# A change to a kernel

A Trainium2 kernel in raw Bass. Each change is traced through the code before it is run; then its result is given, and at the end why.

## The inputs

The reference program's inputs, by name, type and shape:

~~~text
x: float32 [2, 1024, 256]
ctx_768: float32 [2, 77, 192]
L0_xattn_Wq: float32 [256, 1024]
L0_xattn_Wk: float32 [192, 1024]
L0_xattn_Wv: float32 [192, 1024]
L0_xattn_Wo: float32 [1024, 256]
L0_xattn_bo: float32 [256]
L0_ffn_Ws1: float32 [256, 128]
L0_ffn_Ws2: float32 [128, 256]
L0_ffn_W1: float32 [8, 256, 128]
L0_ffn_W2: float32 [8, 128, 256]
L0_ffn_Wr: float32 [256, 8]
~~~

## The kernel

This version passes the check below. Parts that the changes do not touch are left out, as marked.

~~~python
from contextlib import ExitStack
import concourse.bass as bass
from concourse import mybir
from concourse.alu_op_type import AluOpType as ALU
F32 = mybir.dt.float32
F32R = mybir.dt.float32r
I32 = mybir.dt.int32
ACT = mybir.ActivationFunctionType
X = mybir.AxisListType.X
P = 128
# ... lines 11 to 24 stand in the diff
    KC = -(-HK // P)
# ... lines 26 to 38 stand in the diff
    HO = LO + P
    assert PB == 512 and HO + P == 1024
    with ExitStack() as ctx:
        def sb(name, shape, dt=F32):
            return ctx.enter_context(nc.sbuf_tensor(name, shape, dt))
        def psum(name, shape):
# ... lines 45 to 59 stand in the diff
        u_lo = sb("u_lo", [P, B, KC, D], F32R)
        bo_sb = sb("bo_sb", [P, D])
        wsr_sb = sb("wsr_sb", [P, DCH, NL])
        wsr_c = sb("wsr_c", [P, DCH, NL])
        ws2_sb = sb("ws2_sb", [P, D])
        ws2_hi = sb("ws2_hi", [P, D], F32R)
# ... lines 66 to 74 stand in the diff
        x_sb = sb("x_sb", [P, TILES, D])
        xt_sb = sb("xt_sb", [P, DCH, B, TQ])
# ... lines 77 to 84 stand in the diff
        probs = sb("probs", [P, 2, KC * P])
        pt_hi = sb("pt_hi", [P, KC * P + P], F32R)
        pt_lo = sb("pt_lo", [P, KC * P + P], F32R)
        g_sb = sb("g_sb", [P, D])
# ... lines 89 to 118 left out
        xn = x_sb[:, 0, :]
        xnt = x_sb[:, 1, :].rearrange("p (c n) -> p c n", c=DCH)
        hr = xt_flat[:, 0:E * P].rearrange("p (e n) -> p e n", e=E)
        s_ps = psum("s_ps", [P, 4, 512])
        g_ps = psum("g_ps", [P, 1024])
        o_ps = psum("o_ps", [P, 512])
        f_ps = psum("f_ps", [P, 512])
# ... lines 126 to 133 stand in the diff
        x_in = [sem(f"x_in{i}") for i in range(4)]
        y_out = sem("y_out")
        w12_in = sem("w12_in")
        const_ready = sem("const_ready")
        fill_ready = sem("fill_ready")
        wmean_ready = sem("wmean_ready")
        ws2hi_ready, ws2lo_ready = sem("ws2hi_ready"), sem("ws2lo_ready")
# ... lines 141 to 148 stand in the diff
        ahi_ready = sem("ahi_ready")
        alo_ready = sem("alo_ready")
        wsr_ready = sem("wsr_ready")
        u_ready = [sem(f"u_ready{b}") for b in range(B)]
        uhi_ready = [sem(f"uhi_ready{b}") for b in range(B)]
        ulo_ready = [sem(f"ulo_ready{b}") for b in range(B)]
        ulast_ready = sem("ulast_ready")
        ulasthi_ready = sem("ulasthi_ready")
        ulastlo_ready = sem("ulastlo_ready")
        bn1_done, mv1_done, var1_done = sem("bn1_done"), sem("mv1_done"), sem("var1_done")
        rstd1_done = sem("rstd1_done")
# ... lines 160 to 162 left out
        exp_done = sem("exp_done")
# ... lines 164 to 192 left out
        def hidden_units(t):
            return o_ps[:, 0:P] if isinstance(t, int) and t == TILES - 1 else f_ps[:, D:D + FE]
        x_rows = x.rearrange("b (n p) d -> p n b d", p=P)
        out_rows = out.rearrange("b (n p) d -> p n b d", p=P)
        xt_rows = x_t.rearrange("(c p) (b n) -> p c b n", p=P, b=B)
        y_pairs = y_sb[:, :, :].rearrange("p (n b) d -> p n b d", b=B)
        x_pairs = x_sb[:, :, :].rearrange("p (n b) d -> p n b d", b=B)
        NB = TQ // P
        GB = NB // 4
        def pairs(eng, first, last, step):
            with eng.Fori(first // 2, last // 2) as j:
                for par in range(2):
                    step(2 * j + par, par)
# ... lines 206 to 221 stand in the diff
            def load_x_t(i):
                for c in range(DCH):
                    sp.dma_start(xt_sb[:, c, :, i * GB * P:(i + 1) * GB * P],
                                 xt_rows[:, c, :, i * GB * P:(i + 1) * GB * P]).then_inc(xt_in[i], 16)
            def load_x(i):
# ... lines 227 to 234 stand in the diff
            sp.dma_start(ws2_sb[:, :], ws2).then_inc(ws2_in, 16)
            for i in range(1, 4):
                load_x_t(i)
                load_x(i)
            def keep_x1(k):
                sp.wait_ge(x1_ready, 2 * k + 2)
                sp.dma_start(x1_sb[:, bass.ds(2 * k, 2), :], x1_tr[:, :, :]).then_inc(x1_kept, 16)
            def store(k):
                sp.wait_ge(y_ready, 2 * k + 2)
                sp.dma_start(out_rows[:, k, :, :], y_sb[:, bass.ds(2 * k, 2), :]).then_inc(y_out, 16)
            keep_x1(0)
            with sp.Fori(1, NB) as k:
                keep_x1(k)
                store(k - 1)
            for b in range(B):
                sp.wait_ge(y_ready, 2 * (NB - 1) + b + 1)
                sp.dma_start(out_rows[:, NB - 1, b, :], y_sb[:, 2 * (NB - 1) + b, :]).then_inc(y_out, 16)
            sp.wait_ge(y_out, 16 * (NB + 1))
            sp.wait_ge(gs, GATE_STEPS)
            any_open = sp.value_load(flag[0:1, 0:1], min_val=0, max_val=1)
            with sp.If(any_open > 0):
                sp.dma_start(w1_sb[:, :, :, :].rearrange("p e c f -> p (e c) f"),
                             w1.rearrange("e (c p) f -> p (e c) f", p=P)).then_inc(w12_in, 16)
                sp.dma_start(w2_sb[:, :, :], w2.rearrange("e p d -> p e d")).then_inc(w12_in, 16)
                with sp.Fori(0, NB) as k:
                    sp.wait_ge(r_acc, 2 * k + 2)
                    sp.dma_start(out_rows[:, k, :, :], y_sb[:, bass.ds(2 * k, 2), :]).then_inc(r_out, 16)
                sp.wait_ge(r_out, 16 * NB)
# ... lines 263 to 283 stand in the diff
                    mm.then_inc(a_ready, 1)
            def three(out_ap, hi, lo, rhs_hi, rhs_lo, first, last):
# ... lines 286 to 307 stand in the diff
                for half, c in parts:
                    if isinstance(t, int) and t == 0 and c == 0:
                        pe.wait_ge(alo_ready, (half + 1) * H // 2)
                    cols = slice(half * HALF, (half + 1) * HALF)
                    mm = three(s_ps[:, 2 * par + half, 0:HALF], xt_hi[:, par, c, :], xt_lo[:, par, c, :],
                               a_hi[:, c, par, cols], a_lo[:, c, par, cols], c == 0, c == DCH - 1)
                if parts[-1] == (1, 1):
                    mm.then_inc(s_ready, 1)
            def transposes(t, par):
                if live(t, TILES):
                    pe.wait_ge(probs_ready, 2 * t + 1)
                    for c in range(KC):
                        if (c + 1) * P > HALF and c * P <= HALF:
                            pe.wait_ge(probs_ready, 2 * t + 2)
                        to = pt_bank(t, par, c) if c < KC - 1 else g_ps[:, LO:LO + P]
                        mm = pe.transpose(to, probs[:, par, c * P:(c + 1) * P], ident[:, :])
                        if c == KC - 2 or (late(t) and c == 1):
                            mm.then_inc(pt_done, 1)
                if live(t - 2, TILES):
                    pe.wait_ge(h2_ready, t - 1)
                    mm = pe.transpose(g_ps[:, HO:HO + P], h2[:, par, :], ident[:, :])
                return mm
            def transposes_x1(t, par, mm):
                if live(t - 1, TILES):
                    pe.wait_ge(x1_ready, t)
                    for c in range(DCH):
                        mm = pe.transpose(g_ps[:, XO + c * P:XO + (c + 1) * P],
                                          x1_tr[:, 1 - par, c * P:(c + 1) * P], ident[:, :])
                mm.then_inc(g_done, 1)
            def ffn_rows(t):
                pe.wait_ge(ptlo_last, t + 1)
                return three(f_ps[:, 0:D], pt_hi[:, KC * P:], pt_lo[:, KC * P:], ws2_hi[:, :], ws2_lo[:, :], True, True)
            def ffn(t, par):
                pe.wait_ge(g_ready, t)
                if not isinstance(t, int) or t >= 2:
                    pe.wait_ge(logits_done, t - 1)
                if not isinstance(t, int) or t >= 3:
                    pe.wait_ge(y_ready, t - 2)
                for c in range(DCH):
                    mm = pe.matmul(f_ps[:, D:D + NL], g_sb[:, c * P:(c + 1) * P], wsr_c[:, c, :],
                                   start=c == 0, stop=c == DCH - 1)
                if live(t - 2, TILES):
                    mm = ffn_rows(t)
# ... lines 351 to 360 stand in the diff
                        pe.wait_ge(ptlo_ready, pt_count(t, 1))
                    if c == KC - 1:
                        pe.wait_ge(ptlo_last, t + 1)
                    k = slice(0, P if c < KC - 1 else KLAST)
                    mm = three(o_ps[:, 0:D], pt_hi[k, c * P:(c + 1) * P], pt_lo[k, c * P:(c + 1) * P],
                               u_hi[k, par, c, :], u_lo[k, par, c, :], c == 0, c == KC - 1)
                mm.then_inc(o_ready, 1)
            def step(t, par):
                mm = transposes(t, par)
                if live(t + 2, TILES) and live(t - 1, TILES):
                    scores(t + 2, par, ((0, 0),))
                    transposes_x1(t, par, mm)
                    scores(t + 2, par, ((0, 1), (1, 0), (1, 1)))
                else:
                    transposes_x1(t, par, mm)
                    if live(t + 2, TILES):
                        scores(t + 2, par)
                if live(t - 1, TILES):
                    ffn(t, par)
                attention(t, par)
            pe.wait_ge(fill_ready, 1)
            for _ in range(WARM_UP):
# ... lines 383 to 410 stand in the diff
            pairs(pe, 2, TILES - 2, step)
            def turned_hidden(to, x1_t):
                for c in range(DCH):
                    mm = pe.matmul(to, wsr_c[:, c, 0:FE], x1_t[:, c * P:(c + 1) * P], start=c == 0, stop=c == DCH - 1)
                mm.then_inc(f_ready, 1)
            def late_logits(t, x1_t):
                for c in range(DCH):
                    mm = pe.matmul(s_ps[:, 2 * (t % 2) + 1, 0:E], x1_t[:, c * P:(c + 1) * P], wsr_c[:, c, FE:NL],
                                   start=c == 0, stop=c == DCH - 1)
                mm.then_inc(last_logits, 1)
            def late_rows(t):
                pe.wait_ge(h2_ready, t + 1)
                pe.matmul(s_ps[:, 2 * (t % 2), 0:D], h2[:, t % 2, :], ws2_sb[:, :], start=True, stop=True).then_inc(last_ready, 1)
# ... lines 424 to 441 left out
            pe.matmul(o_ps[0:1, 0:1], gate_any[:, 0:1], mean_of[:, 0:1], start=True, stop=True).then_inc(gs, 1)
            pe.wait_ge(gs, GATE_STEPS)
            any_open = pe.value_load(flag[0:1, 0:1], min_val=0, max_val=1)
            with pe.If(any_open > 0):
                pe.wait_ge(w12_in, 32)
                with pe.Fori(0, TILES) as t:
                    pe.wait_ge(r_x, t + 1)
                    for c in range(DCH):
                        mm = pe.transpose(g_ps[:, c * P:(c + 1) * P], xn[:, c * P:(c + 1) * P], ident[:, :])
                    mm.then_inc(r_xt, 1)
                    pe.wait_ge(r_xtc, t + 1)
                    for e in range(E):
                        for c in range(DCH):
                            mm = pe.matmul(s_ps[:, e // 4, (e % 4) * P:(e % 4 + 1) * P], w1_sb[:, e, c, :], xnt[:, c, :],
                                           start=c == 0, stop=c == DCH - 1)
                    mm.then_inc(r_h, 1)
                    pe.wait_ge(r_hc, t + 1)
                    for e in range(E):
                        mm = pe.matmul(routed_banks[e // 2][:, (e % 2) * D:(e % 2 + 1) * D], hr[:, e, :], w2_sb[:, e, :],
                                       start=True, stop=True)
                    mm.then_inc(r_y, 1)
        @block.scalar
        def _(act):
            def copy_transposes(t, par):
                if late(t) and t < TILES:
                    for pair in range(2):
                        act.wait_ge(pt_done, pt_count(t, pair))
                        act.activation(pt_hi[:, 2 * pair * P:2 * (pair + 1) * P], (g_ps[:, 0:2 * P], s_ps[:, 2 * par, 0:2 * P])[pair],
                                       ACT.Copy).then_inc(pthi_ready, 1)
                elif live(t, TILES):
                    act.wait_ge(pt_done, t + 1)
                    act.activation(pt_hi[:, 0:PB], g_ps[:, 0:PB], ACT.Copy).then_inc(pthi_ready, 1)
                act.wait_ge(g_done, t + 1)
                if isinstance(t, int) and t == TILES:
                    act.activation(g_last[:, :], g_ps[:, XO:XO + D], ACT.Copy).then_inc(g_ready, 1)
                elif live(t - 1, TILES):
                    act.activation(g_sb[:, :], g_ps[:, XO:XO + D], ACT.Copy).then_inc(g_ready, 1)
                if live(t, TILES):
                    n = last_columns(t)
                    act.activation(pt_hi[:, PB:PB + n], g_ps[:, LO:LO + n], ACT.Copy).then_inc(pthi_last, 1)
            def exps(t, par, half):
# ... lines 483 to 489 left out
                e.then_inc(exp_done, 1)
# ... lines 491 to 493 left out
            def step(t, par):
                copy_transposes(t, par)
                if live(t + 1, TILES):
                    exps(t + 1, 1 - par, 1)
                if live(t - 1, TILES):
                    relu(t - 1, 1 - par)
                if live(t + 2, TILES):
                    exps(t + 2, par, 0)
            def hi_of_u(b, i, bank):
                act.wait_ge(u_ready[b], i + 1)
                act.activation(u_hi[:, b, 2 * i:2 * i + 2, :].rearrange("p c d -> p (c d)"), bank[:, :], ACT.Copy).then_inc(uhi_ready[b], 1)
            for g in range(H // 2):
# ... lines 506 to 539 stand in the diff
            for t in range(TILES - 2, TILES + 1):
                step(t, t % 2)
            act.wait_ge(gs, 3)
            act.activation(gap_e[:, :], gap_s[:, :], ACT.Exp).then_inc(gs, 1)
            act.wait_ge(gs, GATE_STEPS)
            any_open = act.value_load(flag[0:1, 0:1], min_val=0, max_val=1)
            with act.If(any_open > 0):
                with act.Fori(0, TILES) as t:
                    act.wait_ge(r_xt, t + 1)
                    act.activation(xnt, g_ps[:, 0:D].rearrange("p (c n) -> p c n", c=DCH), ACT.Copy).then_inc(r_xtc, 1)
# ... lines 550 to 554 left out
        def _(pool):
            def turned_x(t, par):
                if isinstance(t, int) and t % (2 * GB) == 0:
                    pool.wait_ge(xt_in[t // (2 * GB)], 32)
                if not isinstance(t, int) or t >= 2:
                    pool.wait_ge(s_ready, t - 1)
                src = xt_sb[:, :, par, bass.ds((t // 2) * P if isinstance(t, int) else block_col(t, par), P)]
                if isinstance(t, int) and t < 2:
                    pool.tensor_copy(xt_hi[:, par, :, :], src).then_inc(xthi_first, 1)
                    pool.wait_ge(xthi_first, t + 1)
                else:
                    pool.tensor_copy(xt_hi[:, par, :, :], src).then_inc(xthi_done, 1)
                    wait_apart(pool, xthi_done, t - 1)
                pool.tensor_tensor(xt_lo[:, par, :, :], src, xt_hi[:, par, :, :].bitcast(F32), ALU.subtract).then_inc(xt_ready, 1)
# ... lines 569 to 577 stand in the diff
                hs = slice(half * H // 2, (half + 1) * H // 2)
                pool.tensor_tensor(rows, rows, recip[:, par, hs].unsqueeze(2).broadcast_to([P, H // 2, TK]),
                                   ALU.mult).then_inc(probs_ready, 1)
            def step(t, par):
                normalise(t, par, 0)
                if isinstance(t, int) and t == 0:
                    normalise(t, par, 1)
                    turned_x(t + 2, par)
                else:
                    if live(t + 2, TILES):
                        turned_x(t + 2, par)
                    normalise(t, par, 1)
                pool.tensor_tensor(xb_sb[:, par, :], x_sb[:, t, :], bo_sb[:, :], ALU.add).then_inc(xb_ready, 1)
            pool.memset(ident[:, :], 0.0).then_inc(const_ready, 1)
            pool.memset(pow_neg[:, :], -0.5).then_inc(const_ready, 1)
            pool.memset(pow_pos[:, :], 0.5).then_inc(const_ready, 1)
            pool.wait_ge(const_ready, 3)
            pool.affine_select(out=ident[:, :], in_=ident[:, :], compare_op=ALU.not_equal, fill=1.0, base=0,
# ... lines 596 to 607 stand in the diff
            pool.wait_ge(bo_in, 16)
            pool.wait_ge(x_in[0], 32)
            step(0, 0)
            for i in range(1, 4):
# ... lines 612 to 622 stand in the diff
                pool.wait_ge(rvar2_done, done)
# ... lines 624 to 645 stand in the diff
            def aggregate_x1(t, par):
                wait_apart(dve, bn2_done, t + 1)
                dve.bn_aggr(mv2[:, par, :], bn2[:, par, :]).then_inc(mv2_done, 1)
            def variance_x1(t, par):
                dve.wait_ge(mv2_done, t + 1)
                dve.tensor_scalar(var2[:, par:par + 1], mv2[:, par, 1:2], EPS, None, ALU.add).then_inc(var2_done, 1)
            def rvar_x1(t, par):
                dve.wait_ge(var2_done, t + 1)
                dve.reciprocal(rvar2[:, bass.ds(t, 1)], var2[:, par:par + 1]).then_inc(rvar2_done, 1)
# ... lines 655 to 659 left out
            def neg_maxima(t, par):
                if isinstance(t, int) and t == 0:
                    dve.wait_ge(rstd1_done, 1)
# ... lines 663 to 665 left out
            def reciprocals(t, par, half):
                dve.wait_ge(exp_done, 2 * t + half + 1)
                hs = slice(half * H // 2, (half + 1) * H // 2)
                dve.reciprocal(recip[:, par, hs], sums[:, par, hs]).then_inc(recip_ready, 1)
            def lo_of_transposes(t, par):
                if late(t):
                    for pair in range(2):
                        at = slice(2 * pair * P, 2 * (pair + 1) * P)
                        dve.wait_ge(pthi_ready, pt_count(t, pair))
                        dve.tensor_tensor(pt_lo[:, at], (g_ps[:, 0:2 * P], s_ps[:, 2 * par, 0:2 * P])[pair], pt_hi[:, at].bitcast(F32),
                                          ALU.subtract).then_inc(ptlo_ready, 1)
                    return
                dve.wait_ge(pthi_ready, t + 1)
                dve.tensor_tensor(pt_lo[:, 0:PB], g_ps[:, 0:PB], pt_hi[:, 0:PB].bitcast(F32),
                                  ALU.subtract).then_inc(ptlo_ready, 1)
            def lo_of_last(t, par):
                dve.wait_ge(pthi_last, t + 1)
                n = last_columns(t)
                dve.tensor_tensor(pt_lo[:, PB:PB + n], g_ps[:, LO:LO + n], pt_hi[:, PB:PB + n].bitcast(F32),
                                  ALU.subtract).then_inc(ptlo_last, 1)
            def attended(t, par):
# ... lines 687 to 690 left out
                dve.tensor_tensor(x1_tr[:, par, :], o_ps[:, 0:D], xb_sb[:, par, :], ALU.add).then_inc(x1_ready, 1)
# ... lines 692 to 694 left out
            def top_logits(t, par):
                if late(t):
                    dve.wait_ge(last_logits, t - LAST + 1)
                    rows = s_ps[:, 2 * par + 1, 0:E]
                else:
                    wait_apart(dve, f_ready, t + 1)
                    rows = f_ps[:, D + FE:D + NL]
                dve.max(top8[:, par, :], rows).then_inc(top_done, 1)
                dve.tensor_copy(logits[:, t, :], rows).then_inc(logits_done, 1)
            def logit_gap(t, par):
                dve.wait_ge(top_done, t + 1)
                dve.tensor_scalar(gap[:, bass.ds(t, 1)], top8[:, par, 1:2], top8[:, par, 0:1], None, ALU.subtract).then_inc(gap_done, 1)
            def result(t, par):
                if late(t):
                    dve.wait_ge(last_ready, t - LAST + 1)
                    rows = s_ps[:, 2 * par, 0:D]
                    x1_rows = x1_tr[:, par, :]
                else:
                    dve.wait_ge(f_ready, t + 2)
                    rows = f_ps[:, 0:D]
                    dve.wait_ge(x1_kept, 8 * (t - par) + 16)
                    x1_rows = x1_sb[:, t, :]
# ... lines 717 to 734 stand in the diff
                    top_logits(t - 1, 1 - par)
                attended(t, par)
                if live(t - 1, TILES):
                    logit_gap(t - 1, 1 - par)
                if live(t - 2, TILES):
                    result(t - 2, par)
                reciprocals(t + 2, par, 0)
            def lo_of_u(b, i, bank):
                dve.wait_ge(uhi_ready[b], i + 1)
                at = (slice(None), b, slice(2 * i, 2 * i + 2), slice(None))
# ... lines 745 to 752 stand in the diff
                dve.wait_ge(wq_in[i], 16)
                dve.tensor_reduce(wq_mean[:, 0, hs], wqt_sb[:, hs, :], X, ALU.add).then_inc(wqs, 1)
                dve.wait_ge(wqs, 2 * i + 1)
                dve.tensor_scalar(wq_mean[:, 1, hs], wq_mean[:, 0, hs], 1.0 / D, None, ALU.mult).then_inc(wqs, 1)
# ... lines 757 to 769 stand in the diff
                dve.tensor_tensor(a_lo[at], a_banks[h][:, 0:DCH * BK].rearrange("p (c b k) -> p c b k", c=DCH, b=B),
                                  a_hi[at].bitcast(F32), ALU.subtract).then_inc(alo_ready, 1)
# ... lines 772 to 810 stand in the diff
                par = t % 2
                lo_of_transposes(t, par)
                if t > LAST:
# ... lines 814 to 841 left out
            dve.tensor_scalar(gap_d[:, :], gap_e[:, :], 1.0, None, ALU.add).then_inc(gs, 1)
# ... lines 843 to 847 left out
            dve.tensor_scalar(flag[:, :], o_ps[0:1, 0:1], 0.0, None, ALU.is_gt).then_inc(gs, 1)
            dve.wait_ge(gs, GATE_STEPS)
            any_open = dve.value_load(flag[0:1, 0:1], min_val=0, max_val=1)
            with dve.If(any_open > 0):
                dve.wait_ge(x1_kept, 16 * NB)
                with dve.Fori(0, TILES) as t:
                    dve.bn_stats(r_bn[:, :], x1_sb[:, t, :]).then_inc(r_dve, 1)
# ... lines 855 to 858 left out
                    dve.bn_aggr(r_mv[:, :], r_bn[:, :]).then_inc(r_dve, 1)
                    dve.wait_ge(r_dve, 11 * t + 4)
                    dve.tensor_scalar(xn, x1_sb[:, t, :], r_mv[:, 0:1], rstd2[:, bass.ds(t, 1)],
                                      ALU.subtract, ALU.mult).then_inc(r_x, 1)
# ... lines 863 to 865 left out
                    for e in range(E):
                        acc = dve.scalar_tensor_tensor(
                            out=y_sb[:, t, :], in0=routed_banks[e // 2][:, (e % 2) * D:(e % 2 + 1) * D],
                            scalar=gate_e[:, e:e + 1], in1=y_sb[:, t, :], op0=ALU.mult, op1=ALU.add)
# ... lines 870 to 873 left out
    return nc
def kernel(x, ctx_768, L0_xattn_Wq, L0_xattn_Wk, L0_xattn_Wv, L0_xattn_Wo, L0_xattn_bo,
           L0_ffn_Ws1, L0_ffn_Ws2, L0_ffn_W1, L0_ffn_W2, L0_ffn_Wr):
# ... lines 877 to 890 stand in the diff
    nc = bacc.Bacc("TRN2", target_bir_lowering=False, num_devices=1)
    ins = [nc.dram_tensor(name, a.shape, mybir.dt.from_np(a.dtype), kind="ExternalInput").ap() for name, a in arrays.items()]
    out = nc.dram_tensor("out", x.shape, mybir.dt.from_np(x.dtype), kind="ExternalOutput").ap()
    program(nc, *ins, out)
    result = run_bass_kernel_spmd(nc, [arrays], core_ids=[0])
    return result.results[0]["out"]
~~~

## The check

Each version is built for the chip and then run in the instruction-level simulator with its race detector on. The run must end, and the outputs must be finite and agree with the reference within bounds. A version can fail by a data race, a semaphore race, a deadlock, NaN or inf, wrong values, a read of memory that it has not written, or a refusal by the build. The simulator fills memory that was never written with NaN and refuses most reads of bytes that still belong to an earlier tile.

## Change 1, to the kernel above

~~~diff
--- before.py
+++ after.py
@@ -11,14 +11,14 @@
 EPS = 1e-5
 def live(t, tiles):
     return not isinstance(t, int) or 0 <= t < tiles
-def program(nc, x, x_t, ctx_t, wq_t, wk, wv, wo, bo, ws1, ws2, w1, w2, wr, out):
+def program(nc, x, x_t, ctx_p, wq_t, wk_p, wv_p, wo, bo, ws1, ws2, w1, w2, wr, out):
     B, TQ, D = x.shape
-    TK = ctx_t.shape[1] // B
-    DC = ctx_t.shape[0]
-    H = wk.shape[1] // P
+    TK = ctx_p.shape[2] // B
+    H = wo.shape[0] // P
+    HG = H // 2
+    WB = wk_p.shape[2] // P
     E, _, FE = w1.shape
     DCH = D // P
-    CP = DC // 2
     BK = B * TK
     HK = H * TK
     HALF = H // 2 * TK
@@ -26,13 +26,13 @@
     KLAST = HK - (KC - 1) * P
     TILES = B * TQ // P
     TG = TILES // 4
-    STATS = ((0, 2), (2, 2 * TG), (2 * TG, 3 * TG), (3 * TG, TILES))
     NL = FE + E
     SCALE2 = float(P) ** -0.5
     assert B == 2 and FE == P and TILES % 4 == 0 and HALF <= 512 and KC == 5 and DCH == 2
     GATE_STEPS = 9
-    WARM_UP = 7
-    WK_PARTS = ((0, H // 4), (H // 4, H // 2), (H // 2, H))
+    WARM_UP = 9
+    HALFP = P // 2
+    assert WB == HG + 2 and HG == 4
     PB = (KC - 1) * P
     XO = PB
     LO = XO + D
@@ -45,15 +45,13 @@
             return ctx.enter_context(nc.psum_tensor(name, shape, F32))
         def sem(name):
             return ctx.enter_context(nc.semaphore(name))
-        ctx_sb = sb("ctx_sb", [CP, 2, BK])
+        ctx_sb = sb("ctx_sb", [P, 2, BK])
         wqt_sb = sb("wqt_sb", [P, H, D])
         wq_mean = sb("wq_mean", [P, 2, H])
         wo_sb = sb("wo_sb", [P, H, D])
         kt_sb = sb("kt_sb", [P, H, BK])
-        vt_hi = sb("vt_hi", [P, B, H * (P + TK) + P], F32R)
-        vt_lo = sb("vt_lo", [P, B, H * (P + TK) + P], F32R)
-        wo_hi = sb("wo_hi", [P, H, D], F32R)
-        wo_lo = sb("wo_lo", [P, H, D], F32R)
+        vt_sb = sb("vt_sb", [P, H, BK])
+        ut_sb = sb("ut_sb", [P, DCH, B, HK])
         a_hi = sb("a_hi", [P, DCH, B, HK], F32R)
         a_lo = sb("a_lo", [P, DCH, B, HK], F32R)
         u_hi = sb("u_hi", [P, B, KC, D], F32R)
@@ -66,9 +64,9 @@
         ws2_lo = sb("ws2_lo", [P, D], F32R)
         ident = sb("ident", [P, P])
         mean_of = sb("mean_of", [P, P])
-        pow_neg = sb("pow_neg", [P, 2 * TG])
-        bn1 = sb("bn1", [P, TILES, 6])
-        mv1 = sb("mv1", [P, TILES, 2])
+        pow_neg = sb("pow_neg", [P, 2])
+        bn1 = sb("bn1", [P, 2, 6])
+        mv1 = sb("mv1", [P, 2, 2])
         var1 = sb("var1", [P, TILES])
         rstd1 = sb("rstd1", [P, TILES])
         pow_pos = sb("pow_pos", [P, TILES])
@@ -77,8 +75,8 @@
         xb_sb = sb("xb_sb", [P, 2, D])
         x1_sb = sb("x1_sb", [P, TILES, D])
         assert TILES == 2 * H and H * D == 2 * H * P
-        wk_sb = x1_sb[0:CP, 0:H, :].rearrange("p (c e) d -> p c (e d)", c=2)
-        wv_sb = x1_sb[0:CP, H:2 * H, :].rearrange("p (c e) d -> p c (e d)", c=2)
+        wk_sb = sb("wk_sb", [P, 2, WB, P])
+        wv_sb = sb("wv_sb", [P, 2, WB, P])
         y_sb = sb("y_sb", [P, TILES, D])
         xt_hi = sb("xt_hi", [P, 2, DCH, P], F32R)
         xt_lo = sb("xt_lo", [P, 2, DCH, P], F32R)
@@ -126,8 +124,9 @@
         routed_banks = [s_ps[:, 2, :], s_ps[:, 3, :], o_ps[:, :], f_ps[:, :]]
         a_banks = [s_ps[:, i, :] for i in range(4)] + [g_ps[:, 0:512], g_ps[:, 512:1024], o_ps[:, :], f_ps[:, :]]
         once_banks = [g_ps[:, 0:512], g_ps[:, 512:1024], o_ps[:, :], f_ps[:, :]]
-        ctx_in, wsr_in, wv_in, wo_in, bo_in = (sem(n) for n in ("ctx_in", "wsr_in", "wv_in", "wo_in", "bo_in"))
-        wk_in = {heads[0]: sem(f"wk_in{heads[0]}") for heads in WK_PARTS}
+        ctx_in, wsr_in, wo_in, bo_in = (sem(n) for n in ("ctx_in", "wsr_in", "wo_in", "bo_in"))
+        wk_in = [sem(f"wk_in{i}") for i in range(2)]
+        wv_in = [sem(f"wv_in{i}") for i in range(2)]
         ws2_in = sem("ws2_in")
         wq_in = [sem(f"wq_in{i}") for i in range(2)]
         xt_in = [sem(f"xt_in{i}") for i in range(4)]
@@ -141,8 +140,9 @@
         kt_ready = sem("kt_ready")
         kt_copied = sem("kt_copied")
         vt_ready = sem("vt_ready")
-        vthi_ready, vtlo_ready = sem("vthi_ready"), sem("vtlo_ready")
-        wohi_ready, wolo_ready = sem("wohi_ready"), sem("wolo_ready")
+        vt_copied = sem("vt_copied")
+        ut_ready = sem("ut_ready")
+        ut_copied = sem("ut_copied")
         wqs = sem("wqs")
         wq_ready = sem("wq_ready")
         a_ready = sem("a_ready")
@@ -206,16 +206,14 @@
         def wait_apart(eng, semaphore, count):
             eng.wait_ge(const_ready, 4)
             eng.wait_ge(semaphore, count)
-        def vt_heads(vt):
-            return vt[:, :, 0:H * (P + TK)].rearrange("p b (h n) -> p h b n", h=H)
         block = ctx.enter_context(nc.Block())
         @block.sync
         def _(sp):
-            sp.dma_start(ctx_sb[:, :, :], ctx_t.rearrange("(c p) n -> p c n", p=CP)).then_inc(ctx_in, 16)
-            for heads in WK_PARTS:
-                cols = slice(heads[0] * P, heads[1] * P)
-                sp.dma_start(wk_sb[:, :, cols], wk.rearrange("(c p) n -> p c n", p=CP)[:, :, cols]).then_inc(wk_in[heads[0]], 16)
-            sp.dma_start(wv_sb[:, :, :], wv.rearrange("(c p) n -> p c n", p=CP)).then_inc(wv_in, 16)
+            sp.dma_start(ctx_sb[:, :, :], ctx_p).then_inc(ctx_in, 16)
+            for i in range(2):
+                sp.dma_start(wk_sb[:, i, :, :].rearrange("p e c -> p (e c)"), wk_p[:, i, :]).then_inc(wk_in[i], 16)
+            for i in range(2):
+                sp.dma_start(wv_sb[:, i, :, :].rearrange("p e c -> p (e c)"), wv_p[:, i, :]).then_inc(wv_in[i], 16)
             for i in range(2):
                 sp.dma_start(wqt_sb[:, i * H // 2:(i + 1) * H // 2, :],
                              wq_t.rearrange("(h p) d -> p h d", p=P)[:, i * H // 2:(i + 1) * H // 2, :]).then_inc(wq_in[i], 16)
@@ -227,8 +225,8 @@
                 for b in range(B):
                     sp.dma_start(x_pairs[:, i * GB:(i + 1) * GB, b, :], x_rows[:, i * GB:(i + 1) * GB, b, :]).then_inc(x_in[i], 16)
             load_x_t(0)
+            load_x(0)
             sp.dma_start(wo_sb[:, :, :], wo.rearrange("(h p) d -> p h d", p=P)).then_inc(wo_in, 16)
-            load_x(0)
             sp.dma_start(wsr_sb[:, :, 0:FE], ws1.rearrange("(c p) f -> p c f", p=P)).then_inc(wsr_in, 16)
             sp.dma_start(wsr_sb[:, :, FE:NL], wr.rearrange("(c p) e -> p c e", p=P)).then_inc(wsr_in, 16)
             sp.dma_start(bo_sb[:, :], bo.rearrange("(a d) -> a d", a=1).broadcast_to([P, D])).then_inc(bo_in, 16)
@@ -263,21 +261,27 @@
         @block.tensor
         def _(pe):
             def context_rows(w, w_in, banks, ready):
-                for g in range(H // 2):
-                    if 2 * g in w_in:
-                        pe.wait_ge(w_in[2 * g], 16)
-                    for h in (2 * g, 2 * g + 1):
-                        for c in range(2):
-                            mm = pe.matmul(banks[g][:, (h % 2) * BK:(h % 2 + 1) * BK], w[:, c, h * P:(h + 1) * P],
-                                           ctx_sb[:, c, :], start=c == 0, stop=c == 1)
-                    mm.then_inc(ready, 1)
+                for i in range(2):
+                    pe.wait_ge(w_in[i], 16)
+                    for j in range(HG):
+                        h = HG * i + j
+                        pe.matmul(banks[h // 2][:, (h % 2) * BK:(h % 2 + 1) * BK], w[:, i, j, :], ctx_sb[:, 0, :],
+                                  start=h % 2 == 0, stop=False)
+                    for j in range(2):
+                        for half in range(2):
+                            h = HG * i + 2 * half + j
+                            rows = slice(half * HALFP, (half + 1) * HALFP)
+                            mm = pe.matmul(banks[h // 2][:, j * BK:(j + 1) * BK], w[rows, i, HG + j, :],
+                                           ctx_sb[rows, 1, :], start=False, stop=j == 1)
+                            if j == 1:
+                                mm.then_inc(ready, 1)
             def make_a():
                 for h in range(H):
                     pe.wait_ge(wq_ready, h // (H // 2) + 1)
                     if h < 4:
                         pe.wait_ge(kt_copied, h + 1)
                     else:
-                        pe.wait_ge(vtlo_ready, h - 3)
+                        pe.wait_ge(vt_copied, h - 3)
                     for c in range(DCH):
                         mm = pe.matmul(a_banks[h][:, c * BK:(c + 1) * BK], wqt_sb[:, h, c * P:(c + 1) * P],
                                        kt_sb[:, h, :], start=True, stop=True)
@@ -286,22 +290,30 @@
                 pe.matmul(out_ap, hi, rhs_hi, start=first, stop=False)
                 pe.matmul(out_ap, lo, rhs_hi, start=False, stop=False)
                 return pe.matmul(out_ap, hi, rhs_lo, start=False, stop=last)
+            def make_ut():
+                for h in range(H):
+                    if h == 0:
+                        pe.wait_ge(wo_in, 16)
+                        pe.wait_ge(vt_copied, H // 2)
+                    pe.wait_ge(alo_ready, H // 2 + h + 1) if h < H // 2 else pe.wait_ge(ut_copied, h - H // 2 + 1)
+                    for c in range(DCH):
+                        mm = pe.matmul(once_banks[h % 4][:, c * BK:(c + 1) * BK], wo_sb[:, h, c * P:(c + 1) * P],
+                                       vt_sb[:, h, :], start=True, stop=True)
+                    mm.then_inc(ut_ready, 1)
             def u_chunk(b, c, to):
                 rows = P if c < KC - 1 else KLAST
-                heads = [h for h in range(H) if h * TK < c * P + rows and (h + 1) * TK > c * P]
-                for h in heads:
-                    if b == 0:
-                        pe.wait_ge(wolo_ready, h // 2 + 1)
-                    at = slice((c + h + 1) * P, (c + h + 1) * P + rows)
-                    mm = three(to[0:rows, :], vt_hi[:, b, at], vt_lo[:, b, at], wo_hi[:, h, :], wo_lo[:, h, :],
-                               h == heads[0], h == heads[-1])
+                for d in range(DCH):
+                    mm = pe.transpose(to[0:rows, d * P:(d + 1) * P], ut_sb[:, d, b, c * P:c * P + rows], ident[:, :])
                 return mm
             def make_u(b, i, bank):
+                pe.wait_ge(ut_copied, -(-(2 * i + 2) * P // TK))
                 for c in (2 * i, 2 * i + 1):
                     mm = u_chunk(b, c, bank[:, (c % 2) * D:(c % 2 + 1) * D])
                 mm.then_inc(u_ready[b], 1)
             def scores(t, par, parts=((0, 0), (0, 1), (1, 0), (1, 1))):
                 if parts[0] == (0, 0):
+                    if isinstance(t, int) and t == 2:
+                        pe.wait_ge(ulastlo_ready, 1)
                     pe.wait_ge(xt_ready, t + 1)
                     if not isinstance(t, int) or t >= 2:
                         pe.wait_ge(exp_done, 2 * t - 2)
@@ -351,10 +363,9 @@
                 mm.then_inc(f_ready, 1)
             def attention(t, par):
                 if isinstance(t, int) and t < 2:
-                    pe.wait_ge(ulo_ready[t], 2)
-                    if t == 0:
-                        pe.wait_ge(ulo_ready[1], 2)
-                        pe.wait_ge(ulastlo_ready, 1)
+                    for b in range(B):
+                        pe.wait_ge(ulo_ready[b], 2)
+                    pe.wait_ge(ulastlo_ready, 1)
                 pe.wait_ge(ptlo_ready, pt_count(t, 0))
                 for c in range(KC):
                     if c == 2 and late(t):
@@ -383,28 +394,28 @@
                 pe.matmul(f_ps[:, 0:P], mean_of[:, :], mean_of[:, :], start=True, stop=True)
             pe.wait_ge(ctx_in, 16)
             context_rows(wk_sb, wk_in, [s_ps[:, g, :] for g in range(4)], kt_ready)
-            context_rows(wv_sb, {0: wv_in}, once_banks, vt_ready)
+            context_rows(wv_sb, wv_in, once_banks, vt_ready)
             make_a()
             scores(0, 0, ((0, 0), (0, 1)))
             pe.wait_ge(wsr_in, 32)
-            pe.wait_ge(fill_ready, 4)
             for c in range(DCH):
                 mm = pe.matmul(s_ps[:, 2, 0:NL], mean_of[:, :], wsr_sb[:, c, :], start=c == 0, stop=c == DCH - 1)
             mm.then_inc(wmean_ready, 1)
             scores(0, 0, ((1, 0), (1, 1)))
             pe.wait_ge(wsr_ready, 1)
             scores(1, 1)
-            make_u(0, 0, g_ps[:, 0:512])
-            make_u(0, 1, g_ps[:, 512:1024])
+            make_ut()
+            pe.wait_ge(const_ready, 4)
+            for i in range(2):
+                for b in range(B):
+                    make_u(b, i, once_banks[2 * i + b])
+            pe.wait_ge(ut_copied, H)
+            pe.wait_ge(exp_done, 1)
             for b in range(B):
-                mm = u_chunk(b, KC - 1, f_ps[:, b * D:(b + 1) * D])
+                mm = u_chunk(b, KC - 1, s_ps[:, 0, b * D:(b + 1) * D])
             mm.then_inc(ulast_ready, 1)
-            pe.wait_ge(ulo_ready[0], 1)
-            make_u(1, 0, g_ps[:, 0:512])
-            make_u(1, 1, o_ps)
-            pe.wait_ge(const_ready, 4)
-            pe.wait_ge(ulo_ready[0], 2)
-            pe.wait_ge(ulo_ready[1], 1)
+            for b in range(B):
+                pe.wait_ge(ulo_ready[b], 1)
             step(0, 0)
             step(1, 1)
             pe.wait_ge(ws2lo_ready, 1)
@@ -506,34 +517,26 @@
                 act.wait_ge(kt_ready, g + 1)
                 act.activation(kt_sb[:, 2 * g:2 * g + 2, :].rearrange("p h n -> p (h n)"), s_ps[:, g, 0:2 * BK],
                                ACT.Copy, scale=SCALE2).then_inc(kt_copied, 1)
-            act.wait_ge(fill_ready, 3)
             for g in range(H // 2):
                 act.wait_ge(vt_ready, g + 1)
-                for h in (2 * g, 2 * g + 1):
-                    v = act.activation(vt_heads(vt_hi)[:, h, :, P:P + TK],
-                                       once_banks[g][:, (h % 2) * BK:(h % 2 + 1) * BK].rearrange("p (b n) -> p b n", b=B), ACT.Copy)
-                v.then_inc(vthi_ready, 1)
+                act.activation(vt_sb[:, 2 * g:2 * g + 2, :].rearrange("p h n -> p (h n)"), once_banks[g][:, 0:2 * BK],
+                               ACT.Copy).then_inc(vt_copied, 1)
             for h in range(H):
                 act.wait_ge(a_ready, h + 1)
                 act.activation(a_hi[:, :, :, h * TK:(h + 1) * TK],
                                a_banks[h][:, 0:DCH * BK].rearrange("p (c b k) -> p c b k", c=DCH, b=B),
                                ACT.Copy).then_inc(ahi_ready, 1)
-                for q in {H // 2 - 1: (0,), H // 2: (1,), H - 1: (2, 3)}.get(h, ()):
-                    hs = slice(2 * q, 2 * q + 2)
-                    act.wait_ge(wo_in, 16)
-                    act.activation(wo_hi[:, hs, :], wo_sb[:, hs, :], ACT.Copy).then_inc(wohi_ready, 1)
             act.wait_ge(ws2_in, 16)
             act.activation(ws2_hi[:, :], ws2_sb[:, :], ACT.Copy).then_inc(ws2hi_ready, 1)
             exps(0, 0, 0)
             exps(0, 0, 1)
-            hi_of_u(0, 0, g_ps[:, 0:512])
-            hi_of_u(0, 1, g_ps[:, 512:1024])
             exps(1, 1, 0)
+            for i in range(2):
+                for b in range(B):
+                    hi_of_u(b, i, once_banks[2 * i + b])
             act.wait_ge(ulast_ready, 1)
-            act.activation(u_hi[0:KLAST, :, KC - 1, :], f_ps[0:KLAST, :].rearrange("p (b d) -> p b d", b=B),
+            act.activation(u_hi[0:KLAST, :, KC - 1, :], s_ps[0:KLAST, 0, :].rearrange("p (b d) -> p b d", b=B),
                            ACT.Copy).then_inc(ulasthi_ready, 1)
-            hi_of_u(1, 0, g_ps[:, 0:512])
-            hi_of_u(1, 1, o_ps)
             step(0, 0)
             step(1, 1)
             pairs(act, 2, TILES - 2, step)
@@ -569,9 +572,9 @@
             def block_col(t, par):
                 return (t - par) * (P // 2)
             def rstd_x(i):
-                pool.wait_ge(var1_done, i + 1)
-                at = slice(*STATS[i])
-                pool.tensor_tensor(rstd1[:, at], var1[:, at], pow_neg[:, 0:at.stop - at.start], ALU.pow).then_inc(rstd1_done, 1)
+                pool.wait_ge(var1_done, 2 * i + 2)
+                at = bass.ds(2 * i, 2)
+                pool.tensor_tensor(rstd1[:, at], var1[:, at], pow_neg[:, :], ALU.pow).then_inc(rstd1_done, 1)
             def normalise(t, par, half):
                 pool.wait_ge(recip_ready, 2 * t + half + 1)
                 rows = probs[:, par, half * HALF:(half + 1) * HALF].rearrange("p (h k) -> p h k", k=TK)
@@ -596,12 +599,7 @@
                                pattern=[[-1, P]], channel_multiplier=1).then_inc(const_ready, 1)
             turned_x(0, 0)
             turned_x(1, 1)
-            for q in range(H // 2):
-                hs = slice(2 * q, 2 * q + 2)
-                pool.wait_ge(wohi_ready, q + 1)
-                pool.tensor_tensor(wo_lo[:, hs, :], wo_sb[:, hs, :], wo_hi[:, hs, :].bitcast(F32), ALU.subtract).then_inc(wolo_ready, 1)
-                if q == 2:
-                    rstd_x(0)
+            rstd_x(0)
             pool.wait_ge(ws2hi_ready, 1)
             pool.tensor_tensor(ws2_lo[:, :], ws2_sb[:, :], ws2_hi[:, :].bitcast(F32), ALU.subtract).then_inc(ws2lo_ready, 1)
             rstd_x(1)
@@ -612,11 +610,10 @@
                 pool.wait_ge(xt_in[i], 32)
                 pool.wait_ge(x_in[i], 32)
             step(1, 1)
-            pairs(pool, 2, TG, step)
-            rstd_x(2)
-            pairs(pool, TG, TG + 2, step)
-            rstd_x(3)
-            pairs(pool, TG + 2, TILES - 2, step)
+            with pool.Fori(1, TILES // 2 - 1) as j:
+                step(2 * j, 0)
+                rstd_x(j + 1)
+                step(2 * j + 1, 1)
             for t in range(TILES - 2, TILES):
                 step(t, t % 2)
             for tiles, done in ((slice(0, LAST), LAST), (slice(LAST, TILES), TILES)):
@@ -624,22 +621,13 @@
                 pool.tensor_tensor(rstd2[:, tiles], rvar2[:, tiles], pow_pos[:, tiles], ALU.pow).then_inc(gs, 1)
         @block.vector
         def _(dve):
-            def stats_of(t):
-                dve.bn_stats(bn1[:, t, :], x_sb[:, t, :]).then_inc(bn1_done, 1)
-            def aggregate_x(t):
-                dve.wait_ge(bn1_done, t + 1)
-                dve.bn_aggr(mv1[:, t, :], bn1[:, t, :]).then_inc(mv1_done, 1)
-            def stats_x(i):
-                for t in range(*STATS[i]):
-                    if t % TG == 0:
-                        dve.wait_ge(x_in[t // TG], 32)
-                    stats_of(t)
-            def variance_x(i):
-                first, last = STATS[i]
-                for t in range(last - 1 if i == 3 else first, last):
-                    aggregate_x(t)
-                dve.wait_ge(mv1_done, last)
-                dve.tensor_scalar(var1[:, first:last], mv1[:, first:last, 1], EPS, None, ALU.add).then_inc(var1_done, 1)
+            def stats_x(t, par):
+                dve.bn_stats(bn1[:, par, :], x_sb[:, t, :]).then_inc(bn1_done, 1)
+            def aggregate_x(t, par):
+                dve.bn_aggr(mv1[:, par, :], bn1[:, par, :]).then_inc(mv1_done, 1)
+            def variance_x(t, par):
+                dve.wait_ge(mv1_done, t + 1)
+                dve.tensor_scalar(var1[:, bass.ds(t, 1)], mv1[:, par, 1:2], EPS, None, ALU.add).then_inc(var1_done, 1)
             def stats_x1(t, par):
                 dve.wait_ge(x1_ready, t + 1)
                 dve.bn_stats(bn2[:, par, :], x1_tr[:, par, :]).then_inc(bn2_done, 1)
@@ -717,18 +705,26 @@
                 dve.wait_ge(rvar2_done, t + 1)
                 dve.scalar_tensor_tensor(out=y_sb[:, t, :], in0=rows, scalar=rvar2[:, bass.ds(t, 1)],
                                          in1=x1_rows, op0=ALU.mult, op1=ALU.add).then_inc(y_ready, 1)
-            def step(t, par):
+            def step(t, par, ahead=None):
                 lo_of_transposes(t, par)
                 if live(t - 1, TILES):
                     stats_x1(t - 1, 1 - par)
+                if ahead:
+                    stats_x(t + ahead, par)
                 lo_of_last(t, par)
                 if live(t - 1, TILES):
                     aggregate_x1(t - 1, 1 - par)
+                if ahead:
+                    dve.wait_ge(bn1_done, t + ahead + 1)
                 maxima(t + 2, par)
+                if ahead:
+                    aggregate_x(t + ahead, par)
                 reciprocals(t + 1, 1 - par, 1)
                 if live(t - 1, TILES):
                     variance_x1(t - 1, 1 - par)
                 neg_maxima(t + 2, par)
+                if ahead:
+                    variance_x(t + ahead, par)
                 if live(t - 1, TILES):
                     rvar_x1(t - 1, 1 - par)
                     squares(t - 1, 1 - par)
@@ -745,8 +741,6 @@
                 dve.tensor_tensor(u_lo[at], bank[:, :].rearrange("p (c d) -> p c d", c=2), u_hi[at].bitcast(F32),
                                   ALU.subtract).then_inc(ulo_ready[b], 1)
             dve.memset(mean_of[:, :], 1.0 / D).then_inc(fill_ready, 1)
-            dve.memset(vt_hi[:, :, :].bitcast(F32), 0.0).then_inc(fill_ready, 1)
-            dve.memset(vt_lo[:, :, :].bitcast(F32), 0.0).then_inc(fill_ready, 1)
             dve.memset(probs[:, :, HK:KC * P], 0.0).then_inc(fill_ready, 1)
             for i in range(2):
                 hs = slice(i * H // 2, (i + 1) * H // 2)
@@ -757,13 +751,6 @@
                 dve.wait_ge(wqs, 2 * i + 2)
                 dve.tensor_tensor(wqt_sb[:, hs, :], wqt_sb[:, hs, :],
                                   wq_mean[:, 1, hs].unsqueeze(2).broadcast_to([P, H // 2, D]), ALU.subtract).then_inc(wq_ready, 1)
-            for g in range(H // 2):
-                dve.wait_ge(vthi_ready, g + 1)
-                for h in (2 * g, 2 * g + 1):
-                    v = dve.tensor_tensor(vt_heads(vt_lo)[:, h, :, P:P + TK],
-                                          once_banks[g][:, (h % 2) * BK:(h % 2 + 1) * BK].rearrange("p (b n) -> p b n", b=B),
-                                          vt_heads(vt_hi)[:, h, :, P:P + TK].bitcast(F32), ALU.subtract)
-                v.then_inc(vtlo_ready, 1)
             for h in range(H):
                 dve.wait_ge(ahi_ready, h + 1)
                 at = (slice(None), slice(None), slice(None), slice(h * TK, (h + 1) * TK))
@@ -772,39 +759,51 @@
             dve.wait_ge(wmean_ready, 1)
             dve.tensor_tensor(wsr_c[:, :, :], wsr_sb[:, :, :],
                               s_ps[:, 2, 0:NL].unsqueeze(1).broadcast_to([P, DCH, NL]), ALU.subtract).then_inc(wsr_ready, 1)
-            stats_x(0)
-            variance_x(0)
+            dve.wait_ge(x_in[0], 32)
+            for t in range(2):
+                stats_x(t, t)
+            for t in range(2):
+                dve.wait_ge(bn1_done, t + 1)
+                aggregate_x(t, t)
+            for t in range(2):
+                variance_x(t, t)
             maxima(0, 0)
             neg_maxima(0, 0)
             maxima(1, 1)
             neg_maxima(1, 1)
-            stats_x(1)
-            variance_x(1)
-            reciprocals(0, 0, 0)
-            reciprocals(0, 0, 1)
-            lo_of_u(0, 0, g_ps[:, 0:512])
-            lo_of_u(0, 1, g_ps[:, 512:1024])
-            stats_x(2)
-            variance_x(2)
+            for h in range(H):
+                dve.wait_ge(ut_ready, h + 1)
+                dve.tensor_copy(ut_sb[:, :, :, h * TK:(h + 1) * TK],
+                                once_banks[h % 4][:, 0:DCH * BK].rearrange("p (c b k) -> p c b k", c=DCH, b=B)).then_inc(ut_copied, 1)
+                if h == 4:
+                    reciprocals(0, 0, 0)
+                if h == 6:
+                    reciprocals(0, 0, 1)
             reciprocals(1, 1, 0)
-            lo_of_u(1, 0, g_ps[:, 0:512])
+            for t in range(2, TG):
+                stats_x(t, t % 2)
+            for t in range(2, TG):
+                dve.wait_ge(bn1_done, t + 1)
+                aggregate_x(t, t % 2)
+            for t in range(2, TG):
+                variance_x(t, t % 2)
+            for i in range(2):
+                for b in range(B):
+                    lo_of_u(b, i, once_banks[2 * i + b])
             dve.wait_ge(ulasthi_ready, 1)
-            dve.tensor_tensor(u_lo[0:KLAST, :, KC - 1, :], f_ps[0:KLAST, :].rearrange("p (b d) -> p b d", b=B),
+            dve.tensor_tensor(u_lo[0:KLAST, :, KC - 1, :], s_ps[0:KLAST, 0, :].rearrange("p (b d) -> p b d", b=B),
                               u_hi[0:KLAST, :, KC - 1, :].bitcast(F32), ALU.subtract).then_inc(ulastlo_ready, 1)
-            lo_of_u(1, 1, o_ps)
             dve.wait_ge(rstd1_done, 2)
-            for t in range(TG):
-                step(t, t % 2)
-                if t == 0:
-                    dve.wait_ge(x_in[3], 32)
-                stats_of(3 * TG + t)
-                if t > 0:
-                    aggregate_x(3 * TG + t - 1)
-            variance_x(3)
-            dve.wait_ge(rstd1_done, 3)
-            pairs(dve, TG, 2 * TG, step)
-            dve.wait_ge(rstd1_done, 4)
-            pairs(dve, 2 * TG, TILES - 4, step)
+            dve.wait_ge(x_in[1], 32)
+            for t in range(2):
+                step(t, t, TG)
+            dve.wait_ge(x_in[2], 32)
+            dve.wait_ge(x_in[3], 32)
+            with dve.Fori(1, (TILES - TG) // 2) as j:
+                dve.wait_ge(rstd1_done, j + 2)
+                for par in range(2):
+                    step(2 * j + par, par, TG)
+            dve.wait_ge(rstd1_done, TILES // 2)
             for t in range(TILES - 4, LAST):
                 step(t, t % 2)
             for t in (LAST, LAST + 1):
@@ -877,14 +876,20 @@
     import numpy as np
     from concourse import bacc
     from concourse.bass_utils import run_bass_kernel_spmd
+    def context_rows(c):
+        return np.stack([c[:P], np.concatenate([c[P:], c[P:]])], axis=1)
+    def weight_rows(w):
+        halves = w.reshape(w.shape[0], 2, -1, P)
+        tail = halves[P:].reshape(P // 2, 2, 2, 2, P).transpose(2, 0, 1, 3, 4).reshape(P, 2, 2, P)
+        return np.concatenate([halves[:P], tail], axis=2).reshape(P, 2, -1)
     x = np.asarray(x)
     context = np.asarray(ctx_768)
     arrays = {
         "x": x,
         "x_t": x.reshape(-1, x.shape[-1]).T,
-        "ctx_t": context.reshape(-1, context.shape[-1]).T,
+        "ctx_p": context_rows(context.reshape(-1, context.shape[-1]).T),
         "wq_t": np.asarray(L0_xattn_Wq).T,
-        "wk": L0_xattn_Wk, "wv": L0_xattn_Wv, "wo": L0_xattn_Wo, "bo": L0_xattn_bo,
+        "wk_p": weight_rows(np.asarray(L0_xattn_Wk)), "wv_p": weight_rows(np.asarray(L0_xattn_Wv)), "wo": L0_xattn_Wo, "bo": L0_xattn_bo,
         "ws1": L0_ffn_Ws1, "ws2": L0_ffn_Ws2, "w1": L0_ffn_W1, "w2": L0_ffn_W2, "wr": L0_ffn_Wr,
     }
     arrays = {f"in_{name}": np.ascontiguousarray(a) for name, a in arrays.items()}
~~~

### Trace

1. Hunks in order.
- Signature and sizes: `H = wo.shape[0] // P`, `HG`, `WB`; `CP`, `DC`, `STATS`, `WK_PARTS` go; `WARM_UP = 9`.
- Buffers: `vt_hi/lo` and `wo_hi/lo` go; `vt_sb`, `ut_sb`, own `wk_sb`/`wv_sb` come; `bn1`, `mv1` shrink to two slots.
- Semaphores: `wk_in`, `wv_in` lists; `vt_copied`, `ut_ready`, `ut_copied` come.
- SP: packed loads; `load_x(0)` before `wo_sb`.
- PE: new `context_rows`, `make_ut`, transposing `u_chunk`, new waits in `make_u`, `scores`, `attention`; the start-up sequence changes.
- ACT: `vt_sb` copies, u copies over `once_banks`, last chunk from `s_ps` bank 0.
- Pool: `rstd_x` per pair of tiles, inside a loop.
- DVE: rolling statistics, `ut_sb` copies, two memsets removed.
- Host: `context_rows`, `weight_rows`.

2. Sizes. The asserts give HG = 4, so H = 8, and D = 256. KC = 5 puts TK between 65 and 80; with TK = 77, BK = 154, HK = 616, KLAST = 104, HALF = 308, TILES = 16, TG = 4. Bytes per partition removed: 2×14144 + 2×8192 = 44672. Added: 4928 + 9856 + 2×6144 = 27072. Space falls.

3. Packing. `halves[P:]` has 64 rows and splits as (p, i, half, j, col); the transpose makes row = half·64 + p. On PE, `h = HG * i + 2 * half + j` with `w[rows, i, HG + j, :]` picks that block, and `ctx_sb[rows, 1, :]` carries the tail context twice. The DMA sides are both [128, 768]. The indices agree.

4. Do the start flags in `context_rows` destroy a partial sum? Even h starts its bank and clears the bits; odd h has `start=False` and finds its columns clear, so it overwrites. Tails add onto set bits. The Trainium skill's PSUM page names this idiom for two groups in one bank with disjoint columns. The half-0 tails go to bank 2i and the half-1 tails to bank 2i+1, so the two row tiles never share a bank. `kt_ready` rises on j = 1 of each half, when both heads of that bank are complete: 1, 2, then 3, 4. It closes.

5. `make_a`: h = 0..3 wait `kt_copied` 1..4, and h = 4..7 wait `vt_copied` 1..4, which frees `once_banks[0..3]` (ACT is now their only reader). `scores(0, 0)` waits `alo_ready` 4 then 8, covering `s_ps` banks 0 to 3.

6. Removed fill waits. `probs[:, :, HK:KC * P]` is still set by DVE, but PE no longer waits for it. Is it ordered with the transposes? DVE is strict FIFO; its later `recip_ready` leads Pool to `probs_ready`, which PE awaits. The passing code already uses one increment for two instructions of one engine (`v.then_inc`). It closes through that chain.

7. Statistics. Step t does `stats_x(t + 4)`, waits `bn1_done` t+5, then aggregates and waits `mv1_done` t+5. Slot par was last used by t+2, whose aggregate was awaited in its own variance. DVE at loop j waits `rstd1_done` j+2, which needs Pool's `rstd_x(j + 1)` after Pool step(2j). That step needs `recip_ready` 4j+2, posted by DVE step 2j-1, and `rstd_x(j + 1)` needs `var1_done` 2j+4, also from step 2j-1. For j = 1: 6 and 6, available. The Pool loop runs j = 1..6, giving `rstd1_done` = 8 = TILES // 2. DVE loop j = 1..5 covers t = 2..11, statistics 6..15. No cycle appears.

8. `make_ut` by hand, banks `once_banks[h % 4]`. Heads 0..3 wait `alo_ready` 5..8 and fill banks 0..3. Heads 4, 5, 6, 7 wait `ut_copied` 1, 2, 3, 4 and refill banks 0, 1, 2, 3. DVE copies head h after `ut_ready` h+1 and raises `ut_copied` to h+1. On leaving, PE knows only `ut_copied` ≥ 4; heads 4..7 may still wait in banks 0..3.

9. `make_u(0, 0, once_banks[0])` follows, after `pe.wait_ge(const_ready, 4)`, which Pool raises early and which says nothing of DVE copies. Its wait is `pe.wait_ge(ut_copied, -(-(2 * i + 2) * P // TK))`: for i = 0, -256 // 77 = -4, so 4. That covers the data, columns 0..255 of `ut_sb`, heads 0..3. Does it cover the bank? Bank 0 holds head 4 in columns 0..307, whose reader raises `ut_copied` to 5. The transposes write columns 0..511 of the same bank on all four quadrants. The wait for 4 is already met by head 7's wait, so it orders nothing further.

10. Could another wait order DVE's copy of head 4 before these writes? Between head 7's matmuls and the transposes PE executes only the `const_ready` and `ut_copied` 4 waits. DVE's copy of head 4 follows head 3's copy, exactly the event that lets PE go on, so the two streams run at nearly the same time. `make_u(1, 0, once_banks[1])` also waits 4, where head 5 needs 6. For i = 1, -512 // 77 = -7, so 7: bank 2 (head 6) is covered, bank 3 (head 7, needing 8) is not. Any TK from 65 to 80 gives 4 for i = 0, so the hole does not depend on TK.

11. Consequence. The PSUM page states that a TensorE write beside a VectorE read in one bank and quadrant collides, with no arbitration. The DVE `tensor_copy` of head 4 and the PE transposes into `g_ps[:, 0:512]` are unordered accesses to the same bytes.

12. Remaining places. The last u chunk waits `ut_copied` 8 and `exp_done` 1 before taking `s_ps` bank 0; `scores(2)` waits `ulastlo_ready`. Step 0 waits `ulo_ready` 1 for both b before reusing `g_ps`; `attention(0)` waits 2 for `o_ps` and `f_ps`. ACT and DVE visit u banks in PE's order. These close.

13. Weighing. No deadlock, stale name or space problem showed in the printed lines. The hazard in steps 9 and 10 stands on every schedule: transposes into bank 0 with only `ut_copied` ≥ 4, while head 4's copy needs 5. The forecast is a data race between PE and DVE on `once_banks[0]`, repeated on banks 1 and 3.

Verdict before the run: it fails with a data race (chance of passing: 4 in 100).

### Result

The version failed with a data race.

~~~text
PsumBankConflict: PSUM bank conflict (core 0): PE WRITE(g_ps) and the earlier DVE READ(g_ps) both use PSUM bank 4, partitions 0-31, and nothing orders them: the earlier instruction is DVE instruction #32 and engine PE is only synchronized with DVE instructions through #31.
Prior Instruction I-1127 : DVE TensorCopy wait:S[ut_ready]>=5 out=[dt.float32@ut_sb_set+308:[[2464, 128], [616, 4], [1, 77]]] in=[dt.float32@g_ps_set:[[1024, 128], [1, 308]]]  update:S[ut_copied]++1
Current Instruction I-304 :  PE Matmult wait:S[ut_copied]>=4 out=[dt.float32@g_ps_set:[[1024, 128], [1, 128]]] in=[dt.float32@ident_set:[[128, 128], [1, 128]], dt.float32@ut_sb_set:[[2464, 128], [1, 128]]] start_tensor_calc=True stop_tensor_calc=True is_transpose=True tile_size=(128, 128) tile_position=(0, 0) 
~~~

## Trying a fix

Steps 9 and 10 found this. PSUM bank 4 is `once_banks[0]`; DVE instruction #32, which waits `ut_ready` 5, is head 4's copy, while PE's transpose waits only `ut_copied` 4. The repair must count both data and bank reader: `H // 2 + 2 * i + b + 1` gives 5 to 8, which also mends banks 1 and 3.

~~~diff
--- before.py
+++ after.py
@@ -307,5 +307,5 @@
                 return mm
             def make_u(b, i, bank):
-                pe.wait_ge(ut_copied, -(-(2 * i + 2) * P // TK))
+                pe.wait_ge(ut_copied, max(-(-(2 * i + 2) * P // TK), H // 2 + 2 * i + b + 1))
                 for c in (2 * i, 2 * i + 1):
                     mm = u_chunk(b, c, bank[:, (c % 2) * D:(c % 2 + 1) * D])
~~~

Each u transpose now follows the copy that last read its bank: 5, 6, 7, 8 in call order, and the maximum keeps the data wait. DVE reaches all eight copies without any u chunk; its two reciprocals inside that loop need only the exponentials of tile 0, which precede the u copies on ACT. No cycle or extra space arises. The remaining risk is a later fault that this stop hid, in the rolling statistics or the left-out lines. Chance of passing: 85 in 100.

The patched version passed the check.

The run confirms that the patched wait removes the conflict and that no second fault stood behind it in this check; it was not run on a chip. The patch cures the fault: each wait names the bank's own last reader. Transposes into banks 0 to 2 may still run while DVE copies later heads from the other banks. "Each u transpose" is too wide: the last chunk goes to `s_ps` bank 0, under waits left unchanged.

## Why change 1 failed

The rule comes from the code and the message: a write to a bank must be ordered, by its own wait or by an earlier one, after the last reads of the same partitions there by other engines. A wait counted for a transpose's source need not cover its destination: here it covers bank 2, but not banks 0, 1 and 3.

Before the change, `scores(0, 0)` waited `alo_ready` up to 8 ahead of the first `make_u`, so DVE had finished with the banks it took. `make_ut` gave them a later reader.

A chip is exposed too: the Trainium skill's PSUM page says a TensorE write meeting a VectorE read in one bank and quadrant is not arbitrated, raises an error and spoils reads. Whether they overlap in time there was not run.

The trace in hindsight. The forecast was right. Step 9 decided it by separating the data from the bank, and step 10 by showing that no other wait closes the gap; both hold.

The TK = 77 taken in step 2 is confirmed by the 616 and 77 in the printed access patterns. Bank 1 (wait 4, need 6) and bank 3 (wait 7, need 8) recount correctly, but the failing run stopped at the first pair, so neither was shown to fail by a run; the patched version waits 6 and 8 there. Steps 3 to 7 and 12 closed their doubts, and the patched version passes with those lines unchanged, though no run tested those hunks alone.

To carry over. When a change reuses PSUM banks, check that each new write is ordered, by its own wait or by an earlier one, after two things: the copies that produce its source, and the last reads of the bank it overwrites.
